# A change to a kernel

A Trainium2 kernel in raw Bass. Each change is traced through the code before it is run; then its result is given, and at the end why.

## The inputs

From the reference program:

~~~python
kernel_name = 'mk_decoder_postln_d1_seqx_r4_370b8a'
~~~

The reference program's inputs, by name, type and shape:

~~~text
x: float32 [2, 512, 1024]
ctx_4096: float32 [2, 1024, 1024]
L0_attn_w_q: float32 [1024, 4096]
L0_attn_w_k: float32 [1024, 1024]
L0_attn_w_v: float32 [1024, 1024]
L0_attn_w_o: float32 [4096, 1024]
L0_attn_w_lq: float32 [1024, 256]
L0_attn_w_lk: float32 [256, 4096]
L0_attn_w_lv: float32 [1024, 4096]
L0_attn_w_lo: float32 [4096, 1024]
L0_xattn_x1_scale: float32 [1]
L0_xattn_x1_zp: float32 [1]
L0_xattn_x2_scale: float32 [1]
L0_xattn_x2_zp: float32 [1]
L0_ffn_weight: float32 [1024, 1024]
~~~

## The kernel

This version passes the check below. Parts that the changes do not touch are left out, as marked.

~~~python
from contextlib import ExitStack
import numpy as np
import concourse.bass as bass
from concourse import mybir
ALU = mybir.AluOpType
ACT = mybir.ActivationFunctionType
F32 = mybir.dt.float32
F32R = mybir.dt.float32r
BF16 = mybir.dt.bfloat16
RMAX = bass.bass_isa.ReduceOp.max
P = 128
B, S, D = 2, 512, 1024
H, KVH, HD = 32, 8, 128
# ... lines 14 to 18 left out
TT = S // P
N = 512
# ... lines 21 to 27 left out
C_LK, C_KV, C_Q, C_LV, C_PREV, C_OWN, CHUNKS = 0, 2, 6, 14, 22, 30, 38
# ... lines 29 to 41 left out
UNITS = 8
# ... lines 43 to 73 left out
def scores_made(G, u, i, first=False):
# ... lines 75 to 89 left out
def unused(g, c):
    return isinstance(g, int) and g == 0 and C_PREV <= c < C_OWN
def chunk(b, g, c):
    return b * PER_BATCH + C_LQ + g * CHUNKS + c
def program(nc, wstream, xt, x, ctxt, wf, cos, sin, mask, ident, quant, out):
    ctx = ExitStack()
    with ctx:
        def sem(name):
            return ctx.enter_context(nc.semaphore(name))
# ... lines 99 to 122 left out
        with ExitStack() as mem:
# ... lines 124 to 132 left out
            o_hi, o_lo = (sb(n, [P, UNITS, S], F32R, mem) for n in ("o_hi", "o_lo"))
# ... lines 134 to 154 left out
        parked_0, parked = at(112, "parked_0", [P, D], F32), at(80, "parked", [P, TT - 1, D], F32)
        q2 = at(164, "q2", [P, KT, D], BF16)
        q1f, q1 = at(180, "q1f", [P, 2, D], F32), at(188, "q1", [P, 2, D], BF16)
        q1T_1 = at(192, "q1T_1", [P, 2, D], BF16)
        corr1 = at(196, "corr1", [P, D], F32)
        x_first = at(132, "x_first", [P, KT, S], F32)
        def tile(i):
            return xs[:, i] if i < TT else acc[:, i - TT]
        def product_of(t):
            return parked_0[:] if t == 0 else parked[:, t - 1]
        IS1, IS2, Z1, Z2, RZ1, RZ2, D1, D2, S12, KD, ND1, ND2 = range(12)
        XS, WS, INV, C1, C2, C3, EPS_AT, W_PART, W_RUN, W_ALL, X_PART, X_ALL, NRZ1 = range(12, 25)
        def col(c):
            return sc[:, c:c + 1]
        scratch = probs[:].rearrange("p a n -> p (a n)")
        rope_a = [scratch[:, 1024 * i:1024 * i + 512] for i in range(2)]
        rope_b = [scratch[:, 1024 * i + 512:1024 * i + 1024] for i in range(2)]
        v_raw = scratch[:, 2048:2560]
        def rope_at(i, late):
            return x_first[:, i - HG - 1] if late and i > HG else rope_a[i % 2]
        x_raw = [scratch[:, 1024 * i:1024 * (i + 1)] for i in range(2)]
        BANK_A = [ctx.enter_context(nc.psum_tensor(f"bank_a{i}", [P, N], F32)) for i in range(4)]
        BANK_B = [ctx.enter_context(nc.psum_tensor(f"bank_b{i}", [P, N], F32)) for i in range(4)]
        consts_in = sem("consts_in")
        x_in = [sem(f"x_in{i}") for i in range(2)]
        x_first_in = [sem(f"x_first_in{k}") for k in range(KT)]
        first_hi_done, first_lo_done = sem("first_hi_done"), sem("first_lo_done")
        x_hi_done = sem("x_hi_done")
        x_lo_done = sem("x_lo_done")
        acc_in = sem("acc_in")
        raw_in = [sem(f"raw_in{s}") for s in range(RAW)]
        hi_done = sem("hi_done")
        lo_done = sem("lo_done")
        chunk_used = sem("chunk_used")
        lq_ready, lq_hi_done, lq_lo_done = sem("lq_ready"), sem("lq_hi_done"), sem("lq_lo_done")
        lk_ready = sem("lk_ready")
        kv_ready = sem("kv_ready")
        q_ready = sem("q_ready")
        lv_ready = sem("lv_ready")
        rope_read = sem("rope_read")
        rope_sum = sem("rope_sum")
        rope_hi = sem("rope_hi")
        rope_lo = sem("rope_lo")
        v_copied = sem("v_copied")
        vT_ready, v_hi_done, v_lo_done = sem("vT_ready"), sem("v_hi_done"), sem("v_lo_done")
        lv_hi_done, lv_lo_done = sem("lv_hi_done"), sem("lv_lo_done")
        scores_ready = sem("scores_ready")
        scores_seen = sem("scores_seen")
        masked = sem("masked")
        exped = sem("exped")
        inverted = sem("inverted")
        normed = sem("normed")
# ... lines 207 to 212 stand in the diff
        added = sem("added")
        ln_stats, ln_moments = sem("ln_stats"), sem("ln_moments")
        ln_root, ln_inv, ln_done = sem("ln_root"), sem("ln_inv"), sem("ln_done")
        qv_in = sem("qv_in")
        stage_in = sem("stage_in")
        affine = sem("affine")
        piece_clipped = sem("piece_clipped")
        q2_done = sem("q2_done")
        q2_out = sem("q2_out")
        piece_turn = sem("piece_turn")
        wf_in = sem("wf_in")
        w_part_done, w_run_done = sem("w_part_done"), sem("w_run_done")
        w_scaled = sem("w_scaled")
        w_clipped, piece_hi_done, piece_lo_done = sem("w_clipped"), sem("piece_hi_done"), sem("piece_lo_done")
        wf_out, wf_hi_in, wf_lo_in = sem("wf_out"), sem("wf_hi_in"), sem("wf_lo_in")
        cols_added = sem("cols_added")
        q2_0_in = [sem(f"q2_0_in{h}") for h in range(2)]
        q2_in, xs_in = sem("q2_in"), sem("xs_in")
        r_out = sem("r_out")
        scalars = sem("scalars")
        tables = sem("tables")
        warm = sem("warm")
        dve_step = sem("dve_step")
        q1_shifted, q1_rounded, q1_done = sem("q1_shifted"), sem("q1_rounded"), sem("q1_done")
        q1T_ready, q1T_done = sem("q1T_ready"), sem("q1T_done")
        sums_scaled, sums_added, corr_added = sem("sums_scaled"), sem("sums_added"), sem("corr_added")
        colsum_ready, corr_done = sem("colsum_ready"), sem("corr_done")
        cross_ready, cross_summed = sem("cross_ready"), sem("cross_summed")
        r_stats = sem("r_stats")
        moments_ready, roots_ready = sem("moments_ready"), sem("roots_ready")
        shifts_ready = sem("shifts_ready")
        x2_done = sem("x2_done")
        x_max = sem("x_max")
        w_all, x_all = sem("w_all"), sem("x_all")
        x2T_ready = sem("x2T_ready")
        x2T_hi_done, x2T_lo_done = sem("x2T_hi_done"), sem("x2T_lo_done")
        ffn_ready, ffn_parked, ffn_read = sem("ffn_ready"), sem("ffn_parked"), sem("ffn_read")
        y_done, y_out = sem("y_done"), sem("y_out")
        def wait(eng, s, value):
            if not isinstance(value, int) or value > 0:
                eng.wait_ge(s, value)
        def bank_done(s, G, t, used):
            return (s, 3 * G + t + 1) if t < 3 else (chunk_used, used)
        def load_x(eng, b, quarter):
            if quarter >= 2:
                eng.wait_ge(x_lo_done, quarter - 1)
            eng.dma_start(x_raw[quarter % 2], xt[b, :, 1024 * quarter:1024 * (quarter + 1)])\
               .then_inc(x_in[quarter % 2], 16)
        def load_first(eng, kind, k):
            if kind == "x":
                eng.dma_start(x_first[:, k], xt[0, :, S * k:S * (k + 1)]).then_inc(x_first_in[k], 16)
# ... lines 264 to 268 left out
        def _(sp):
            def load(b, g, c, pos, n):
                slot = RAW_SLOT[pos]
# ... lines 272 to 283 left out
            def load_wf(b, g, j):
# ... lines 285 to 287 left out
                elif j or not isinstance(g, int) or g:
# ... lines 289 to 340 left out
            for c in range(CHUNKS):
                load(b, KVH - 1, c, c, chunk(b, 1, c))
                pieces(b, KVH - 1, c)
                if c == C_OWN:
# ... lines 345 to 376 left out
        def _(pool):
            def low(b, g, c, pos):
                if unused(g, c):
                    if c == C_PREV:
                        pool.wait_ge(lo_done, chunk(b, g, c))
                        pool.sem_inc(lo_done, C_OWN - C_PREV)
                    return
                pool.wait_ge(hi_done, chunk(b, g, c) + 1)
                r, s = RAW_SLOT[pos], SPLIT_SLOT[pos]
                nc.gpsimd.tensor_tensor(w_lo[:, s], w_raw[:, r], w_hi[:, s].bitcast(F32),
                                        ALU.subtract).then_inc(lo_done, 1)
# ... lines 388 to 391 left out
            def piece_low(m):
                pool.wait_ge(piece_hi_done, m + 1)
                nc.gpsimd.tensor_tensor(stage_w[:].bitcast(F32R), stage_w[:], piece_hi[:].bitcast(F32),
                                        ALU.subtract).then_inc(piece_lo_done, 1)
# ... lines 396 to 399 left out
            def behind_normalisation(G, c):
                if c < AHEAD:
                    pool.wait_ge(normed, 4 * (UNITS * (G - 1) + UNITS - 2 + c // 2 + 1))
                elif c > C_PREV + AHEAD:
                    pool.wait_ge(normed, 4 * (UNITS * G + (c - C_PREV - AHEAD) // 2 + 1))
            def group(b, g, first):
                G = g + KVH * b
                for c in range(CHUNKS):
                    if not first or (b == 0 and c >= C_OWN):
# ... lines 409 to 441 left out
        def _(act):
            def high(b, g, c, pos, n):
                r, s = RAW_SLOT[pos], SPLIT_SLOT[pos]
                if unused(g, c):
                    if c == C_PREV:
                        act.wait_ge(hi_done, chunk(b, g, c))
                        act.sem_inc(hi_done, C_OWN - C_PREV)
                    return
                steps = g - n[0]
                act.wait_ge(raw_in[r], 16 * (RAW_USE[n[1]] + steps * RAW_PER_GROUP[r]))
                if SPLIT_BACK[n[1]]:
                    act.wait_ge(chunk_used, chunk(b, g, c) - SPLIT_BACK[n[1]] + 1)
                nc.scalar.activation(w_hi[:, s], w_raw[:, r], ACT.Copy).then_inc(hi_done, 1)
            def high_ahead(b, g, c, table_g):
                c += AHEAD
                over = CHUNKS if table_g < KVH else C_TAIL
                if c < over:
                    high(b, g, c, c, (table_g, chunk(b, table_g, c)))
                elif table_g < KVH:
                    high(b, g + 1, c - CHUNKS, c - CHUNKS, (table_g + 1, chunk(b, table_g + 1, c - CHUNKS)))
                elif b + 1 < B:
                    c -= C_TAIL + C_LQ
                    high(b + 1, 0, c, LQ_POS + C_LQ + c, (0, chunk(b + 1, 0, c)))
            def split_x(b, quarter):
                if quarter == 0:
                    act.wait_ge(chunk_used, chunk(b - 1, KVH - 1, CHUNKS))
                    act.wait_ge(pT_ready, 3 * UNITS * KVH * b)
                    load_x(act, b, 0)
                    load_x(act, b, 1)
                elif quarter < 3:
                    load_x(act, b, quarter + 1)
                act.wait_ge(x_in[quarter % 2], 16 * (quarter // 2 + 1))
                nc.scalar.activation(xT_hi[:, 2 * quarter:2 * quarter + 2].rearrange("p k n -> p (k n)"),
                                     x_raw[quarter % 2], ACT.Copy).then_inc(x_hi_done, 1)
            def first_high(k):
                act.wait_ge(x_first_in[k], 16)
                nc.scalar.activation(xT_hi[:, k], x_first[:, k], ACT.Copy).then_inc(first_hi_done, 1)
            def rotated_high(G, i, hi, late=False):
                act.wait_ge(rope_sum, ROPES * G + i + 1)
                nc.scalar.activation(hi, rope_at(i, late), ACT.Copy).then_inc(rope_hi, 1)
            def exponentials(G, u, first, blocks=(0, 1, 2, 3)):
                before, latent = masked_before(G, u, first), not first and u % 4 >= 2
                for i in blocks:
                    qt, _, at, w = TRI[i]
                    part, low = probs[:, u % 2, at:at + w], row_min[:, u % 2, i:i + 1]
                    of = part
                    if latent and qt == 0:
                        of, low = first_scores[:, u % 2], first_min[:, u % 2:u % 2 + 1]
                    else:
                        act.wait_ge(masked, before + (min(i, 2) if latent else i) + 1)
                    nc.scalar.activation(part, of, ACT.Exp, bias=low, scale=-1.0,
                                         accum_out=row_sum[:, u % 2, i:i + 1]).then_inc(exped, 1)
            def pT_high(G, u, first):
                for i, (bank, at, w) in enumerate(pT_pieces(u, first)):
                    act.wait_ge(pT_ready, 3 * (UNITS * G + u) + i + 1)
# ... lines 497 to 502 stand in the diff
                    if u % 2 == 0:
                        nc.scalar.activation(last_out[:, 0], BANK_B[3][:, w:N], ACT.Copy)
                nc.scalar.activation(o_hi[:, u, 0:w], BANK_B[3][:, 0:w], ACT.Copy).then_inc(o_hi_done, 1)
            def last_high(G, j):
                act.wait_ge(last_summed, 2 * G + j + 1)
                nc.scalar.activation(o_hi[:, 4 * j:4 * j + 2, N - P:N], last_out[:], ACT.Copy).then_inc(last_hi_done, 1)
            def root_of_x1(b, t):
                n = TT * b + t
                act.wait_ge(ln_moments, n + 1)
                act.wait_ge(scalars, 1)
                nc.scalar.activation(spread[:, n:n + 1], moments[:, n, 1:2], ACT.Sqrt,
                                     bias=col(EPS_AT)).then_inc(ln_root, 1)
            def shift_piece(G, j):
                act.wait_ge(stage_in, 16 * (2 * G + j + 1))
                act.wait_ge(scalars, 1)
                nc.scalar.activation(stage[:], stage[:], ACT.Identity, bias=qv[:, 3:4],
                                     scale=col(IS2)).then_inc(affine, 1)
            def piece_high(m):
                act.wait_ge(w_clipped, m + 1)
                wait(act, wf_out, 32 * m)
                nc.scalar.activation(piece_hi[:], stage_w[:], ACT.Copy).then_inc(piece_hi_done, 1)
            def shift_x1(i):
                to = q1f_0 if i < TT else q1f
                act.wait_ge(ln_done, i + 1)
                if i >= TT:
                    act.wait_ge(chunk_used, B * PER_BATCH)
                if i % TT >= 2:
                    act.wait_ge(q1_done, i - 1)
                nc.scalar.activation(to[:, i % 2], acc[:, i % TT], ACT.Relu, bias=qv[:, 1:2],
                                     scale=col(IS1)).then_inc(q1_shifted, 1)
            def centre_q1(i):
                of = q1f_0 if i < TT else q1f
                to = q1_0[:, i] if i < TT else q1[:, i % 2]
                act.wait_ge(q1_rounded, i + 1)
                if i >= TT + 2:
                    act.wait_ge(q1T_ready, i - 1)
                nc.scalar.activation(to, of[:, i % 2], ACT.Identity, bias=col(NRZ1),
                                     accum_out=q1_sums[:, i:i + 1]).then_inc(q1_done, 1)
            def add_sums(i):
                act.wait_ge(q1_done, i + 1)
                nc.scalar.activation(q1_shift[:, i:i + 1], q1_sums[:, i:i + 1], ACT.Copy,
                                     scale=col(C3)).then_inc(sums_scaled, 1)
                act.wait_ge(sums_scaled, i + 1)
                nc.scalar.activation(acc[:, i % TT], acc[:, i % TT], ACT.Identity,
                                     bias=q1_shift[:, i:i + 1]).then_inc(sums_added, 1)
            def copy_q1T(i):
                act.wait_ge(q1T_ready, i + 1)
                bank = BANK_A[i] if i < TT else BANK_B[i % 2]
                to = q1T[:, i] if i < TT else q1T_1[:, i % 2]
                if i >= TT + 2:
                    act.wait_ge(cross_ready, 2 * TT + 2 * (i - TT - 1))
                nc.scalar.activation(to, bank[:].bitcast(BF16), ACT.Copy).then_inc(q1T_done, 1)
# ... lines 555 to 586 left out
            def group(b, g, tg):
# ... lines 588 to 590 left out
                def latent_values_high():
                    for t in range(TT):
                        act.wait_ge(*bank_done(lv_ready, G, t, chunk(b, g, C_PREV)))
                        bank = BANK_A if late else BANK_B
                        nc.scalar.activation(lv_hi[:, t], bank[t][:], ACT.Copy).then_inc(lv_hi_done, 1)
                for c in range(CHUNKS):
# ... lines 597 to 599 left out
                    if late and c == C_OWN - AHEAD:
# ... lines 601 to 610 left out
                    if c == 6:
                        act.wait_ge(chunk_used, chunk(b, g, C_Q))
                        nc.scalar.activation(v_raw, BANK_B[1][:], ACT.Copy).then_inc(v_copied, 1)
                    if c == 7:
                        rotated_high(G, 4, keys_hi[:, 0])
                    if c == 9:
                        act.wait_ge(vT_ready, G + 1)
                        nc.scalar.activation(v_hi[:].rearrange("p t n -> p (t n)"), BANK_B[2][:],
                                             ACT.Copy).then_inc(v_hi_done, 1)
# ... lines 620 to 655 left out
            for b in range(B):
# ... lines 657 to 668 left out
                for l in range(2):
                    act.wait_ge(*((chunk_used, chunk(b, 0, 0)) if l else (lq_ready, b + 1)))
                    nc.scalar.activation(lq_hi[:, l], BANK_B[l][:], ACT.Copy).then_inc(lq_hi_done, 1)
# ... lines 672 to 692 left out
            def x2T_high(i):
                for half in range(2):
                    act.wait_ge(x2T_ready, 2 * i + half + 1)
                    nc.scalar.activation(x2T_hi[i // TT][:, i % TT, N * half:N * (half + 1)],
                                         BANK_B[2 * (i % 2) + half][:], ACT.Copy).then_inc(x2T_hi_done, 1)
            def park(t):
                act.wait_ge(ffn_ready, 2 * t + 2)
                for half in range(2):
                    nc.scalar.activation(product_of(t)[:, N * half:N * (half + 1)],
                                         BANK_A[2 * (t % 2) + half][:], ACT.Copy).then_inc(ffn_parked, 1)
# ... lines 703 to 753 left out
            root(3, NT + 3)
            x2T_high(TT + 3)
            for i in range(TT, NT):
                root(i, NT + i)
        @block.vector
        def _(dve):
            def rotate(G, i, bank, ready, late):
                a, r = rope_at(i, late), rope_b[i % 2]
                if late and i > HG:
                    dve.wait_ge(rope_sum, ROPES * G + i - 1)
                elif i >= 2:
                    dve.wait_ge(rope_lo, ROPES * G + i - 1)
                dve.wait_ge(*ready)
                nc.vector.tensor_tensor(a, bank[:], cos_sb[:], ALU.mult)
                nc.vector.tensor_tensor(r[0:64], bank[64:128], sin_sb[64:128], ALU.mult)
                nc.vector.tensor_tensor(r[64:128], bank[0:64], sin_sb[0:64], ALU.mult).then_inc(rope_read, 1)
                dve.wait_ge(rope_read, ROPES * G + i + 1)
                nc.vector.tensor_tensor(a, a, r, ALU.add).then_inc(rope_sum, 1)
            def rotated_low(G, i, hi, lo, late=False):
                dve.wait_ge(rope_hi, ROPES * G + i + 1)
                nc.vector.tensor_tensor(lo, rope_at(i, late), hi.bitcast(F32), ALU.subtract).then_inc(rope_lo, 1)
            def mask_scores(G, u, first):
                def block(to, of, w, low):
                    nc.vector.tensor_tensor_reduce(
                        out=to, in0=of, in1=mask_sb[:, N - w:N], scale=-SCALE, scalar=3.4e38, op0=ALU.add,
                        op1=ALU.min, accum_out=low).then_inc(masked, 1)
                for i, (qt, bank, at, w) in enumerate(TRI):
                    if qt == 0 and not first and u % 4 >= 2:
                        continue
                    col = at - N * bank
                    if qt == 0:
                        col = PAIR_AT + P * (u % 2) if first else PAIR_AT
                    dve.wait_ge(scores_ready, scores_made(G, u, i, first))
                    if not first and u % 4 == 3 and bank == 2:
                        dve.wait_ge(last_made, 2 * G + u // 4 + 1)
                    dve.sem_inc(scores_seen, 1)
                    block(probs[:, u % 2, at:at + w], BANK_B[bank][:, col:col + w], w, row_min[:, u % 2, i:i + 1])
                if not first and u % 4 < 2:
                    block(first_scores[:, u % 2], BANK_B[2][:, PAIR_AT + P:PAIR_AT + 2 * P], P,
                          first_min[:, u % 2:u % 2 + 1])
            def normalise(G, u):
                dve.wait_ge(exped, 4 * (UNITS * G + u + 1))
                nc.vector.reciprocal(row_inv[:, u % 2], row_sum[:, u % 2]).then_inc(inverted, 1)
                dve.wait_ge(inverted, UNITS * G + u + 1)
                for i, (_, _, at, w) in enumerate(TRI):
                    part = probs[:, u % 2, at:at + w]
                    nc.vector.tensor_scalar(part, part, row_inv[:, u % 2, i:i + 1], None,
                                            ALU.mult).then_inc(normed, 1)
            def pT_low(G, u, first):
                for i, (bank, at, w) in enumerate(pT_pieces(u, first)):
                    hi, lo = pT_part(at, w)
                    dve.wait_ge(pT_hi_done, 3 * (UNITS * G + u) + i + 1)
# ... lines 806 to 813 stand in the diff
                made = BANK_B[2][:, PAIR_AT:PAIR_AT + 2 * P]
                dve.wait_ge(o_hi_done, UNITS * G + 4 * j + 1)
                nc.vector.tensor_tensor(last_out[:, 0], made[:, 0:P], last_out[:, 0], ALU.add)
                nc.vector.tensor_copy(last_out[:, 1], made[:, P:2 * P]).then_inc(last_read, 1)
            def last_sum_of_second(G, j):
                dve.wait_ge(last_read, 2 * G + j + 1)
                nc.vector.tensor_tensor(last_out[:, 1], BANK_B[3][:, N - P:N], last_out[:, 1],
                                        ALU.add).then_inc(last_summed, 1)
            def last_low(G, j):
                dve.wait_ge(last_hi_done, 2 * G + j + 1)
                nc.vector.tensor_tensor(o_lo[:, 4 * j:4 * j + 2, N - P:N], last_out[:],
                                        o_hi[:, 4 * j:4 * j + 2, N - P:N].bitcast(F32),
                                        ALU.subtract).then_inc(last_lo_done, 1)
            def add_part(b, p, half, used, first):
                if first:
                    dve.wait_ge(acc_in, 16 * (b + 1 + (half if b else 0)))
                for t in range(TT):
                    dve.wait_ge(*bank_done(part_ready, p, t, used))
                    if not first:
                        dve.wait_ge(added, 4 * (p - 2) + t + 1)
                    where = acc[:, t, N * half:N * (half + 1)]
                    nc.vector.tensor_tensor(where, BANK_A[t][:], where, ALU.add).then_inc(added, 1)
            def quantise_piece(b, G, j):
                n = 2 * G + j
                dve.wait_ge(affine, n + 1)
                nc.vector.tensor_scalar(stage[:], stage[:], QMIN, QMAX, ALU.max, ALU.min).then_inc(piece_clipped, 1)
                dve.wait_ge(piece_clipped, n + 1)
                wait(dve, q2_out, 16 * n)
                dve.wait_ge(cols_added, n + b + 1)
                nc.vector.tensor_scalar(stage_q[:], stage[:], ROUND, col(RZ2), ALU.add,
                                        ALU.subtract).then_inc(q2_done, 1)
            def largest_weight(G, j):
                m = 2 * G + j
                dve.wait_ge(wf_in, 16 * (m + 1))
                wait(dve, w_run_done, m)
                nc.vector.tensor_reduce(col(W_PART), stage_w[:], mybir.AxisListType.X, ALU.max,
                                        apply_absolute_value=True).then_inc(w_part_done, 1)
                dve.wait_ge(w_part_done, m + 1)
                nc.vector.tensor_tensor(col(W_RUN), col(W_RUN), col(W_PART), ALU.max).then_inc(w_run_done, 1)
            def clip_weights(g, j):
                m = 2 * g + j
                dve.wait_ge(wf_in, 16 * (2 * KVH + m + 1))
                nc.vector.tensor_scalar(stage_w[:], stage_w[:], col(WS), FP8_MAX, ALU.mult, ALU.min).then_inc(w_scaled, 1)
                dve.wait_ge(w_scaled, m + 1)
                nc.vector.tensor_scalar(stage_w[:], stage_w[:], -FP8_MAX, None, ALU.max).then_inc(w_clipped, 1)
            def round_x1(i):
                at_i = (q1f_0 if i < TT else q1f)[:, i % 2]
                dve.wait_ge(q1_shifted, i + 1)
                nc.vector.tensor_scalar(at_i, at_i, QMAX, ROUND, ALU.min, ALU.add).then_inc(q1_rounded, 1)
            def cross_residual(t, half):
                n = TT * half + t
                dve.wait_ge(cross_ready, n + 1)
# ... lines 866 to 881 left out
            def layernorm_of_x1(b, t):
# ... lines 883 to 886 left out
                nc.vector.tensor_scalar(acc[:, t], acc[:, t], moments[:, n, 0:1], spread[:, n:n + 1],
                                        ALU.subtract, ALU.mult).then_inc(ln_done, 1)
# ... lines 889 to 898 left out
            def scalar_work():
# ... lines 900 to 905 left out
                for z, zc, rz, d, nd in ((z1, Z1, RZ1, D1, ND1), (z2, Z2, RZ2, D2, ND2)):
                    link(nc.vector.tensor_scalar(col(zc), z, QMIN, QMAX, ALU.max, ALU.min))
                    link(nc.vector.tensor_scalar(col(rz), col(zc), ROUND, None, ALU.add))
                    link(nc.vector.tensor_scalar(col(zc), col(rz), ROUND, None, ALU.subtract))
                    link(nc.vector.tensor_tensor(col(d), z, col(zc), ALU.subtract))
# ... lines 911 to 921 left out
            def group(b, g, first):
# ... lines 923 to 929 left out
                for i in range(ROPES):
# ... lines 931 to 937 left out
                    elif i not in (0, HG + 1):
                        rotated_low(G, i - 1, *tiles[i - 1][2:])
                    if i == HG:
# ... lines 941 to 944 left out
                        nc.vector.tensor_tensor(v_lo[:].rearrange("p t n -> p (t n)"), BANK_B[2][:],
                                                v_hi[:].bitcast(F32).rearrange("p t n -> p (t n)"),
                                                ALU.subtract).then_inc(v_lo_done, 1)
# ... lines 948 to 961 left out
                def latent_values_low():
                    for t in range(TT):
                        dve.wait_ge(lv_hi_done, TT * G + t + 1)
                        bank = BANK_A if late else BANK_B
                        nc.vector.tensor_tensor(lv_lo[:, t], bank[t][:], lv_hi[:, t].bitcast(F32),
                                                ALU.subtract).then_inc(lv_lo_done, 1)
# ... lines 968 to 1014 left out
            def x_low(b, quarter):
                dve.wait_ge(x_hi_done, quarter + 1)
                k = slice(2 * quarter, 2 * quarter + 2)
                nc.vector.tensor_tensor(xT_lo[:, k].rearrange("p k n -> p (k n)"), x_raw[quarter % 2],
                                        xT_hi[:, k].bitcast(F32).rearrange("p k n -> p (k n)"),
                                        ALU.subtract).then_inc(x_lo_done, 1)
# ... lines 1021 to 1029 left out
            def first_low(c):
                r, s = RAW_SLOT[LQ_POS + c], SPLIT_SLOT[LQ_POS + c]
                dve.wait_ge(hi_done, c + 1)
                nc.vector.tensor_tensor(w_lo[:, s], w_raw[:, r], w_hi[:, s].bitcast(F32),
                                        ALU.subtract).then_inc(lo_done, 1)
            nc.vector.memset(col_part[:, 0, 0:N // 2], 0.0).then_inc(warm, 1)
            for b in range(B):
                if b == 0:
                    for k in range(KT):
                        dve.wait_ge(first_hi_done, k + 1)
                        nc.vector.tensor_tensor(xT_lo[:, k], x_first[:, k], xT_hi[:, k].bitcast(F32),
                                                ALU.subtract).then_inc(first_lo_done, 1)
                        if k % 2:
                            first_low(k // 2)
                for l in range(2):
                    dve.wait_ge(lq_hi_done, 2 * b + l + 1)
                    nc.vector.tensor_tensor(lq_lo[:, l], BANK_B[l][:], lq_hi[:, l].bitcast(F32),
                                            ALU.subtract).then_inc(lq_lo_done, 1)
# ... lines 1048 to 1074 left out
            def layernorm(i, n, done):
                dve.wait_ge(roots_ready, n + 1)
                link(nc.vector.reciprocal(spread[:, i:i + 1], spread[:, i:i + 1]))
                nc.vector.tensor_scalar(tile(i), tile(i), moments[:, i, 0:1], spread[:, i:i + 1],
                                        ALU.subtract, ALU.mult).then_inc(done, 1)
# ... lines 1080 to 1088 left out
            def x2T_low(i):
                for half in range(2):
                    dve.wait_ge(x2T_hi_done, 2 * i + half + 1)
                    part = slice(N * half, N * (half + 1))
                    nc.vector.tensor_tensor(x2T_lo[i // TT][:, i % TT, part], BANK_B[2 * (i % 2) + half][:],
                                            x2T_hi[i // TT][:, i % TT, part].bitcast(F32),
                                            ALU.subtract).then_inc(x2T_lo_done, 1)
# ... lines 1096 to 1198 left out
            for half in range(2):
                where = tile(i)[:, N * half:N * (half + 1)]
                nc.vector.tensor_scalar(where, where, moments[:, i, 0:1], spread[:, i:i + 1],
                                        ALU.subtract, ALU.mult).then_inc(y_done, 1)
        @block.tensor
        def _(pe):
# ... lines 1205 to 1208 left out
            def weights(pos, a, z):
                s = SPLIT_SLOT[pos]
# ... lines 1211 to 1213 left out
            def scores(G, u, first, late):
# ... lines 1215 to 1220 left out
                elif u == 1:
# ... lines 1222 to 1225 left out
                for qt, bank, at, w in TRI:
# ... lines 1227 to 1232 left out
                    elif u == 0:
                        pe.wait_ge(lv_lo_done, TT * G + bank + 1)
                    if qt:
                        keys = keys_hi[:, of, 0:w], keys_lo[:, of, 0:w]
                        to = BANK_B[bank][:, col:col + w]
                    elif first:
                        keys = keys_hi[:, of, 0:P], keys_lo[:, of, 0:P]
                        to = BANK_B[bank][:, PAIR_AT + P * (u % 2):PAIR_AT + P * (u % 2) + P]
                    else:
                        keys = keys_hi[:, 0:h + 2:h + 1, 0:P], keys_lo[:, 0:h + 2:h + 1, 0:P]
                        to = BANK_B[bank][:, PAIR_AT:PAIR_AT + 2 * P].rearrange("p (a n) -> p a n", a=2)
                    last = product(to, q, keys, True, True)
                    if qt or u % 2 == 0 or not first:
                        last.then_inc(scores_ready, 1)
            def transposes(G, u, first):
                if u + 1 < UNITS:
                    pe.wait_ge(masked, masked_before(G, u + 2, first))
                else:
                    pe.wait_ge(pT_lo_done, 3 * (UNITS * G + u))
                pe.wait_ge(normed, 4 * (UNITS * G + u + 1))
                row = {qt: at for qt, _, at, _ in TRI}
                if not first and u % 4 == 2:
                    pe.wait_ge(last_read, 2 * G + u // 4 + 1)
                places = pT_places(u, first)
                for n, (kt, bank, col, _, _) in enumerate(places):
                    for qt in range(kt, TT):
                        src, dst = row[qt] + P * kt, col + P * (qt - kt)
                        last = nc.tensor.transpose(BANK_B[bank][:, dst:dst + P], probs[:, u % 2, src:src + P],
                                                   ident_sb[:])
                    if n + 1 == TT or places[n + 1][1] != bank:
                        last.then_inc(pT_ready, 1)
            def values(G, u, first, late):
                h, latent = unit(u, first)
                pe.wait_ge(pT_lo_done, 3 * (UNITS * G + u + 1))
                if u == (HG if late else 0):
                    pe.wait_ge(lv_lo_done, TT * G + TT)
                if u == 0:
                    pe.wait_ge(v_lo_done, G + 1)
                else:
                    pe.wait_ge(o_lo_done, UNITS * G + u)
                plain = not first and not latent
                if not first and u % 4 == 2:
                    pe.wait_ge(last_summed, 2 * G + u // 4 + 1)
                if plain and u % 2:
                    product(BANK_B[2][:, PAIR_AT:PAIR_AT + 2 * P], (v_hi[:, TT - 1], v_lo[:, TT - 1]),
                            pT_part(LAST + 256, 256), True, True).then_inc(last_made, 1)
                for kt, _, _, at, w in sorted(pT_places(u, first)):
                    if not latent:
                        v = v_hi[:, kt], v_lo[:, kt]
                    else:
                        v = lv_hi[:, kt, HD * h:HD * (h + 1)], lv_lo[:, kt, HD * h:HD * (h + 1)]
                    if plain and kt == TT - 1:
                        continue
                    last = product(BANK_B[3][:, P * kt:N], v, pT_part(at, w), kt == 0,
                                   kt == TT - (2 if plain else 1))
# ... lines 1288 to 1297 stand in the diff
                    last = product(BANK_A[t][:], o, weights(pos, 0, N), u == 0, u == 3)
                    if t == TT - 1:
                        last.then_inc(chunk_used, 1)
                    elif u == 3:
                        last.then_inc(part_ready, 1)
            def column_sums(b):
                pe.wait_ge(cols_added, (2 * KVH + 1) * (b + 1))
                for half in range(2):
                    nc.tensor.matmul(BANK_B[2 + half][:], ones[:], col_part[:, half], start=True,
                                     stop=True).then_inc(colsum_ready, 1)
            def transpose_q1(i):
                pe.wait_ge(q1_done, i + 1)
                bank = BANK_A[i] if i < TT else BANK_B[i % 2]
                of = q1_0[:, i] if i < TT else q1[:, i % 2]
                if i >= TT + 2:
                    pe.wait_ge(q1T_done, i - 1)
                for k in range(KT):
                    last = nc.tensor.transpose(bank[:].bitcast(BF16)[:, P * k:P * (k + 1)],
                                               of[:, P * k:P * (k + 1)], ident_b[:])
                last.then_inc(q1T_ready, 1)
            def early_cross(half, later):
                if not later:
                    pe.wait_ge(q2_0_in[half], 16)
                for k in range(4 * later, 4 * later + 4):
                    for t in range(TT):
                        if k == 0:
                            pe.wait_ge(*((cross_summed, t + 1) if half else (q1T_done, t + 1)))
                        last = nc.tensor.matmul(BANK_A[t][:], q1T[:, t, P * k:P * (k + 1)], q2_0[half][:, k],
                                                start=k == 0, stop=k == KT - 1)
                        if k == KT - 1:
                            last.then_inc(cross_ready, 1)
            def group(b, g, first):
                G = g + KVH * b
                p = 4 * KVH * b + 4 * g - 2
                for l in range(2):
                    split(b, g, C_LK + l)
                    if first:
                        pe.wait_ge(lq_lo_done, 2 * b + l + 1)
                    for h in range(HG):
                        if l == 0 and not first:
                            pe.wait_ge(added, 4 * (p - 1) + h + 1)
                        last = product(BANK_A[h][:], weights(C_LK + l, HD * h, HD * (h + 1)),
                                       (lq_hi[:, l], lq_lo[:, l]), l == 0, l == 1)
                        if h == HG - 1:
                            last.then_inc(chunk_used, 1)
                        elif l == 1:
                            last.then_inc(lk_ready, 1)
                if not first:
                    values(G - 1, UNITS - 1, False, False)
                if not (first and b == 0):
                    pe.wait_ge(pT_lo_done, 3 * UNITS * G)
                for c in range(4):
# ... lines 1350 to 1359 left out
                def queries(k, h):
# ... lines 1361 to 1364 left out
                    last = product(BANK_A[h][:], weights(C_Q + k, HD * h, HD * (h + 1)), xk(k),
                                   k == 0, k == KT - 1)
                    if h == HG - 1:
                        last.then_inc(chunk_used, 1)
                    elif k == KT - 1:
                        last.then_inc(q_ready, 1)
                for k in range(KT - LATE_AHEAD if late else KT):
                    for h in range(HG):
                        queries(k, h)
                    if k == 2:
                        pe.wait_ge(v_copied, G + 1)
                        if b == 0 and first:
                            pe.wait_ge(consts_in, 64)
                        if b and first:
                            pe.wait_ge(corr_done, 2)
                        for t in range(TT):
                            last = nc.tensor.transpose(BANK_B[2][:, P * t:P * (t + 1)], v_raw[:, P * t:P * (t + 1)],
                                                       ident_sb[:])
                        last.then_inc(vT_ready, 1)
                if late:
                    for h in range(HG):
                        for k in range(KT - LATE_AHEAD, KT):
                            queries(k, h)
                def queries_out(t):
                    return rope_read, ROPES * G + HG + 1 + t + 1
                def latent_values(k, tiles, banks):
                    if tiles[0] == 0:
                        split(b, g, C_LV + k)
                    for t in tiles:
                        if k == 0 and late:
                            pe.wait_ge(*queries_out(t))
                        elif k == 0:
                            held = ((rope_read, ROPES * G + HG + 1), (v_copied, G + 1), (v_lo_done, G + 1),
                                    (o_lo_done, UNITS * G))[t]
                            wait(pe, *held)
                        last = product(banks[t][:], xk(k, P * t, P * (t + 1)), weights(C_LV + k, 0, N),
                                       k == 0, k == KT - 1)
                        if t == TT - 1:
                            last.then_inc(chunk_used, 1)
                        elif k == KT - 1:
                            last.then_inc(lv_ready, 1)
                if late:
                    for t in range(TT):
                        for k in range(LATE_AHEAD):
                            latent_values(k, (t,), BANK_A)
                else:
                    for k in range(KT):
                        latent_values(k, range(TT), BANK_B)
                def prev(i):
                    if i == 0:
                        pe.wait_ge(o_lo_done, UNITS * G)
# ... lines 1416 to 1422 stand in the diff
                    free = queries_out if first else (lambda t: (added, 4 * (p + 1) + t + 1))
                    if late:
# ... lines 1425 to 1431 stand in the diff
                            pe.wait_ge(*queries_out(t))
                            transpose_q1(t)
                    if first and b and slot in CROSS_PARTS:
                        early_cross(*CROSS_PARTS[slot])
                    if late:
                        if slot in LATE_VALUES:
                            latent_values(LATE_VALUES[slot], range(TT), BANK_A)
                        if slot == max(LATE_VALUES):
                            nc.tensor.drain().then_inc(chunk_used, C_OWN - C_PREV)
                        if slot in LATE_PARTS:
                            own(LATE_PARTS[slot])
                        return
                    for i in (FIRST_PARTS[slot] if first else (slot,)):
                        prev(i) if i < 8 else own(i - 8)
                if first and not late:
                    nc.tensor.drain().then_inc(chunk_used, C_OWN - C_PREV)
                part(0)
                scores(G, 0, first, late)
                part(1)
                scores(G, 1, first, late)
                for u in range(UNITS):
                    if u < UNITS - 1:
                        part(2 * u + 2)
                    transposes(G, u, first)
                    if u < UNITS - 1:
                        part(2 * u + 3)
                    if u + 2 < UNITS:
                        scores(G, u + 2, first, late)
                    if u < UNITS - 1:
                        values(G, u, first, late)
                if first:
                    nc.tensor.drain().then_inc(last_made, 2)
            def last_output(b, i):
                p = 4 * KVH * (b + 1) - 2
                output(b, KVH, i, TAIL_POS + i, i, p, 4, lambda t: (added, 4 * (p - 1) + t + 1))
            pe.wait_ge(warm, 1)
            zeros = col_part[:, 0, 0:N // 2].bitcast(BF16)
            for n in range(WARM):
                nc.tensor.matmul(BANK_B[3][:], zeros[:, 0:P], zeros, start=True, stop=True)
            def latent_queries_first(c):
                n = chunk(0, 0, c - C_LQ) + 1
                steps = [(part, k, l) for part in range(3) for k in (2 * c, 2 * c + 1) for l in range(2)]
                if c == C_LQ - 1:
                    steps.sort(key=lambda a: a[2])
                for part, k, l in steps:
                    if part == 0:
                        pe.wait_ge(first_hi_done, k + 1)
                        pe.wait_ge(hi_done, n)
                    elif part == 1:
                        pe.wait_ge(first_lo_done, k + 1)
                    else:
                        pe.wait_ge(lo_done, n)
# ... lines 1484 to 1490 left out
            for b in range(B):
# ... lines 1492 to 1512 left out
                for i in range(C_TAIL // 2):
                    if i == 1:
                        values(KVH * (b + 1) - 1, UNITS - 1, False, False)
                    pe.wait_ge(o_lo_done, UNITS * KVH * (b + 1) - (3 - i))
# ... lines 1517 to 1545 left out
            def ffn(i, half):
# ... lines 1547 to 1552 left out
                elif i < TT + 2:
# ... lines 1554 to 1656 left out
~~~

## The check

Each version is built for the chip and then run in the instruction-level simulator with its race detector on. The run must end, and the outputs must be finite and agree with the reference within bounds. A version can fail by a data race, a semaphore race, a deadlock, NaN or inf, wrong values, a read of memory that it has not written, or a refusal by the build. The simulator fills memory that was never written with NaN and refuses most reads of bytes that still belong to an earlier tile.

## Change 1, to the kernel above

~~~diff
--- before.py
+++ after.py
@@ -207,6 +207,7 @@
         pT_ready = sem("pT_ready")
         pT_hi_done, pT_lo_done = sem("pT_hi_done"), sem("pT_lo_done")
         o_ready, o_hi_done, o_lo_done = sem("o_ready"), sem("o_hi_done"), sem("o_lo_done")
+        o_hi_half, o_lo_half = sem("o_hi_half"), sem("o_lo_half")
         last_made, last_read, last_summed = sem("last_made"), sem("last_read"), sem("last_summed")
         last_hi_done, last_lo_done = sem("last_hi_done"), sem("last_lo_done")
         part_ready = sem("part_ready")
@@ -497,6 +498,10 @@
                     nc.scalar.activation(pT_part(at, w)[0], BANK_B[bank][:, 0:w], ACT.Copy).then_inc(pT_hi_done, 1)
             def o_high(G, u, first):
                 act.wait_ge(o_ready, UNITS * G + u + 1)
+                if first:
+                    nc.scalar.activation(o_hi[:, u, 0:N // 2], BANK_B[3][:, 0:N // 2], ACT.Copy).then_inc(o_hi_half, 1)
+                    nc.scalar.activation(o_hi[:, u, N // 2:N], BANK_B[3][:, N // 2:N], ACT.Copy).then_inc(o_hi_done, 1)
+                    return
                 w = N
                 if not first and u % 4 < 2:
                     w = N - P
@@ -806,8 +811,16 @@
                     nc.vector.tensor_tensor(lo, BANK_B[bank][:, 0:w], hi.bitcast(F32),
                                             ALU.subtract).then_inc(pT_lo_done, 1)
             def o_low(G, u, first):
+                if first:
+                    dve.wait_ge(o_hi_half, (UNITS - 1) * (G // KVH) + u + 1)
+                    nc.vector.tensor_tensor(o_lo[:, u, 0:N // 2], BANK_B[3][:, 0:N // 2],
+                                            o_hi[:, u, 0:N // 2].bitcast(F32), ALU.subtract).then_inc(o_lo_half, 1)
+                    dve.wait_ge(o_hi_done, UNITS * G + u + 1)
+                    nc.vector.tensor_tensor(o_lo[:, u, N // 2:N], BANK_B[3][:, N // 2:N],
+                                            o_hi[:, u, N // 2:N].bitcast(F32), ALU.subtract).then_inc(o_lo_done, 1)
+                    return
                 dve.wait_ge(o_hi_done, UNITS * G + u + 1)
-                w = N if first or u % 4 >= 2 else N - P
+                w = N if u % 4 >= 2 else N - P
                 nc.vector.tensor_tensor(o_lo[:, u, 0:w], BANK_B[3][:, 0:w], o_hi[:, u, 0:w].bitcast(F32),
                                         ALU.subtract).then_inc(o_lo_done, 1)
             def last_sum(G, j):
@@ -1288,10 +1301,12 @@
                 last.then_inc(o_ready, 1)
             def split(b, g, c):
                 pe.wait_ge(lo_done, chunk(b, g, c) + 1)
-            def output(b, g, c, pos, i, p, base, free):
+            def output(b, g, c, pos, i, p, base, free, second_half=0):
                 half, u = i // 4, i % 4
                 split(b, g, c)
                 for t in range(TT):
+                    if second_half and t == TT // 2:
+                        pe.wait_ge(o_lo_done, second_half)
                     if u == 0:
                         pe.wait_ge(*(free(t) if half == 0 else (added, 4 * p + t + 1)))
                     o = o_hi[:, base + u, P * t:P * (t + 1)], o_lo[:, base + u, P * t:P * (t + 1)]
@@ -1416,7 +1431,9 @@
                         pe.wait_ge(last_lo_done, 2 * G)
                     output(b, g, C_PREV + i, C_PREV + i, i, p, 4, queries_out)
                 def own(i):
-                    if i < 4:
+                    if i < 4 and first:
+                        pe.wait_ge(o_lo_half, (UNITS - 1) * b + i + 1)
+                    elif i < 4:
                         pe.wait_ge(o_lo_done, UNITS * G + i + 1)
                     if i == 0 and not first:
                         pe.wait_ge(last_lo_done, 2 * G + 1)
@@ -1425,7 +1442,7 @@
                         free = lambda t: (lv_lo_done, TT * G + t + 1)
                     if first and b:
                         free = lambda t: (cross_summed, TT + t + 1)
-                    output(b, g, C_OWN + i, C_OWN + i, i, p + 2, 0, free)
+                    output(b, g, C_OWN + i, C_OWN + i, i, p + 2, 0, free, UNITS * G + i + 1 if first and i < 4 else 0)
                 def part(slot):
                     if first and b and slot == 0:
                         for t in range(TT):
~~~

### Trace

1. Hunks in order.
 - Names: adds semaphores `o_hi_half` and `o_lo_half`.
 - `o_high` (ScalarE): for `first`, two Copies of `BANK_B[3]` into `o_hi[:, u]`, columns 0:256 then 256:512. The first increments `o_hi_half`, the second `o_hi_done`.
 - `o_low` (VectorE): for `first`, two subtractions of the same halves, incrementing `o_lo_half` and `o_lo_done`. The later width expression drops `first`.
 - `output` (TensorE): new argument `second_half`, and a wait on `o_lo_done` at t = 2.
 - `own`: for `first` and i < 4 waits on `o_lo_half` instead, and passes `UNITS * G + i + 1` to `output`.

2. Do the half counts agree across the two batches? The wait is `dve.wait_ge(o_hi_half, (UNITS - 1) * (G // KVH) + u + 1)`. `first` holds for G = 0 and G = 8. On TensorE the loop issues `values(G, u, first, late)` only for u = 0..6. Unit 7 is issued by `values(G - 1, UNITS - 1, False, False)` in the next group. If the ScalarE and VectorE callers follow that shape, `o_hi_half` gains 7 per batch. Batch 0 then waits on 1..7, and batch 1 on 8..14. Those callers are in left-out lines (620 to 655 and 968 to 1014), so the constant 7 rests on the TensorE pattern. TensorE waits on `(UNITS - 1) * b + i + 1`, which is 1..4 for b = 0 and 8..11 for b = 1, the values VectorE reaches after units 0..3. The counts match.

3. Do `o_hi_done` and `o_lo_done` keep their totals? Each half path increments each once, on its second instruction. Unit u of group G still brings them to 8G + u + 1. All other waits, such as `pe.wait_ge(o_lo_done, UNITS * G + u)` in `values`, see the old numbers. ScalarE and VectorE queues are strict FIFO, so the second half's increment follows the first half's. VectorE also waits on the half semaphore explicitly. Nothing is lost here.

4. Can TensorE read `o_hi` or `o_lo` before it is written? Take G = 0, i = 0. `own(0)` waits for `o_lo_half` >= 1. That increment comes from the subtraction over columns 0:256, itself after `o_hi_half` >= 1. In `output`, t = 0 reads columns 0:128 and t = 1 reads 128:256, both covered. At t = 2, `if second_half and t == TT // 2` gives 1 and 2 == 2, so the wait is `o_lo_done` >= 1, and columns 256:512 are covered. For i = 3, G = 8 the value is 68, and unit 3 makes 8·8 + 4 = 68. Parts i = 4..7 pass 0, with no wait of their own. They read units 0..3 again, and `own(3)` has already waited for the full count earlier in the TensorE stream, provided `LATE_PARTS` (batch 0) and `FIRST_PARTS` (batch 1) keep their order; their definitions are left out, and the earlier version rested on that order equally. The operand reads are ordered.

5. Does the earlier start of `output` cause a deadlock? At t = 2 TensorE waits for the second halves from ScalarE and VectorE. Those need `o_ready`, already incremented by `values(G, i)`, plus the preceding work that the old wait before t = 0 also required. The new wait asks nothing that the old one did not, so no cycle is added.

6. Is `BANK_B[3]` overwritten too soon? The next `values` waits for `o_lo_done` of the previous unit, and that increments only after the second subtraction. The first half's subtraction is earlier on the same engine and reads the same bank. Transposes and scores use banks 0 to 2, as far as the printed lines show (`bank` in TRI, PAIR_AT in bank 2), and `output` writes `BANK_A`. TensorE writes stay off bank B3 until both engines are finished.

7. Who else is on `BANK_B[3]` between the two halves? Take G = 0, u = 0.
 - ScalarE finishes `BANK_B[3][:, 0:N // 2]` and increments `o_hi_half` to 1.
 - Its next instruction has no wait and reads `BANK_B[3][:, N // 2:N]`.
 - VectorE passes `dve.wait_ge(o_hi_half, 1)` and reads `BANK_B[3][:, 0:N // 2]` in its subtraction.
 Is any edge between those two reads? The ScalarE second copy waits for nothing from VectorE. The VectorE first subtraction waits only for the first copy; its wait on `o_hi_done` comes after it. So the two reads are unordered, and they start from the same event. Each covers 256 columns on all 128 partitions, so they overlap in time unless VectorE arrives late.

8. Do disjoint columns or two reads make that harmless? N is 512 fp32, 2 KiB, so `BANK_B[3]` is exactly one bank. The Trainium skill's PSUM page says that two different engines on one bank and 32-partition quadrant at once raise `PSUM_COLLISION`. ScalarE read against VectorE read is included, at the same bytes or at disjoint columns, and colliding readers mostly get wrong data. Both reads here span all four quadrants, so nothing separates them. Before the change `dve.wait_ge(o_hi_done, UNITS * G + u + 1)` put the VectorE read after the one ScalarE read of the bank, and that edge is gone for the first half.

9. Does the rest of the code hand a bank over whole? `latent_values_high` and its low part go bank by bank. `x2T_high` uses `2 * (i % 2) + half`, one bank per half. `pT` pieces are incremented when `places[n + 1][1] != bank`, so by bank. In `mask_scores`, `if not first and u % 4 == 3 and bank == 2` waits for `last_made` although qt 0 is skipped there, so it guards the bank rather than the columns. `last_sum_of_second` reads bank 3 with no visible wait on `o_hi_done`; its place after `o_low` is in left-out lines. The new split is the one printed place where two engines are let onto one bank together. Whether the race detector counts a read-read pair is not shown by code; the check's wording names bank conflicts as races.

10. Are the new operands legal? ScalarE and VectorE may read PSUM as fp32. Column 256 starts at byte 1024, aligned. Each VectorE subtraction has one PSUM input and one SBUF input, and the outputs are F32R in SBUF as before. Two more semaphores against the 256 on the core, of which some are reserved, look small, though the total is not fully printed.

11. Weighing. Counts, operand readiness, bank reuse and progress all close. The remaining fault is the unordered ScalarE and VectorE pair on `BANK_B[3]`, in units 0 to 6 of each batch's first group. It is met first at unit 0 of G = 0 on practically every schedule. The forecast is a data race in the form of a PSUM bank conflict. The main doubt is whether the detector reports two reads; if it does not, the version would pass.

Verdict before the run: it fails with a data race (chance of passing: 36 in 100).

### Result

The version failed with a data race.

~~~text
PsumBankConflict: PSUM bank conflict (core 0): DVE READ(bank_b3) and the earlier Activation READ(bank_b3) both use PSUM bank 7, partitions 0-31, and nothing orders them: the earlier instruction is Activation instruction #67 and engine DVE is only synchronized with Activation instructions through #66.
Prior Instruction I-2105 : ACT Activation out=[dt.float32r@o_hi_set+256:[[4096, 128], [1, 256]]] in=[dt.float32@bank_b3_set+256:[[512, 128], [1, 256]], 0, 1, 0] func=ActivationFunctionType.Copy  update:S[o_hi_done]++1
Current Instruction I-4322 : DVE TensorTensor wait:S[o_hi_half]>=1 out=[dt.float32r@o_lo_set:[[4096, 128], [1, 256]]] in=[dt.float32@bank_b3_set:[[512, 128], [1, 256]], dt.float32@o_hi_set:[[4096, 128], [1, 256]]] op=AluOpType.subtract  update:S[o_lo_half]++1
~~~

## Trying a fix

Steps 7 and 8 found it: Activation #67, I-2105, reads `bank_b3` from column 256 while I-4322 on DVE, released by `o_hi_half`>=1, reads columns 0:256 of PSUM bank 7. VectorE must wait for `o_hi_done`; making ScalarE wait instead would risk a cycle in left-out issue orders.

~~~diff
--- before.py
+++ after.py
@@ -813,8 +813,7 @@
             def o_low(G, u, first):
                 if first:
-                    dve.wait_ge(o_hi_half, (UNITS - 1) * (G // KVH) + u + 1)
+                    dve.wait_ge(o_hi_done, UNITS * G + u + 1)
                     nc.vector.tensor_tensor(o_lo[:, u, 0:N // 2], BANK_B[3][:, 0:N // 2],
                                             o_hi[:, u, 0:N // 2].bitcast(F32), ALU.subtract).then_inc(o_lo_half, 1)
-                    dve.wait_ge(o_hi_done, UNITS * G + u + 1)
                     nc.vector.tensor_tensor(o_lo[:, u, N // 2:N], BANK_B[3][:, N // 2:N],
                                             o_hi[:, u, N // 2:N].bitcast(F32), ALU.subtract).then_inc(o_lo_done, 1)
~~~

Both ScalarE reads of bank B3 finish before either VectorE subtraction, as the single read did before the change. TensorE still starts `output` after `o_lo_half`. `o_hi_half` is left without a waiter, which is harmless. No new cross-engine dependence beyond the original one appears, so a deadlock is unlikely. The remaining risk is the count of seven `o_lo_half` increments per batch, which rests on callers in left-out lines, and a second fault hidden behind the first. Chance of passing: 88 in 100.

The patched version passed the check.

The patched version passed, so the VectorE wait on `o_hi_done` cures the conflict; it was not run on a chip. It gives up the overlap of the second Copy with the first subtraction and leaves `o_hi_half` without a waiter. The cause's "VectorE must wait" is too strong: a ScalarE wait on `o_lo_half` would also order the reads. Its cycle and the forecast's seven increments rest on left-out lines; no run tried the cycle.

## Why change 1 failed

The deciding rule is in the message and in the Trainium skill's PSUM page: two engines on one bank and quadrant must be ordered, read against read and disjoint columns included. Before the change, `o_high` read the bank in one Copy for `first`, and the VectorE wait on `o_hi_done` covered it.

A chip would be harmed if the reads overlapped: the skill page reports `PSUM_COLLISION`, status 1004, and mostly wrong data for colliding readers. This version on a chip: not run.

The trace in hindsight. The forecast was right, and steps 7 and 8 decided it. One statement in step 9 is false: the check's wording lists a data race and a semaphore race but does not name bank conflicts, so it gave no ground for expecting the detector to report two reads. The result settles the doubt left in steps 9 and 11, since the detector does report two reads. The patched version kept `o_lo_half` and passed, which supports the readiness and progress findings of steps 4 and 5. Step 2 rested on left-out callers for the 7 per batch, step 4 on the unseen `LATE_PARTS` and `FIRST_PARTS`, and step 6 on left-out bank tables. No second fault was named.

To carry over. When a handoff out of PSUM is split by columns into two signals, check that the producer engine's next piece does not touch the same bank in the same 32-partition quadrant while the consumer engine works on the first; two reads count.
